# A change to a kernel

A Trainium2 kernel in raw Bass. Each change is traced through the code before it is run; then its result is given, and at the end why.

## The inputs

From the reference program:

~~~python
kernel_name = 'mk_xattn_seq_d2_seqx_r4_7c990b'
~~~

The reference program's inputs, by name, type and shape:

~~~text
x: float32 [8, 256, 512]
ctx_2048: float32 [8, 256, 512]
L0_xattn_theta_w: float32 [128, 256]
L0_xattn_theta_b: float32 [128]
L0_xattn_phi_w: float32 [128, 256]
L0_xattn_phi_b: float32 [128]
L0_xattn_g_w: float32 [128, 256]
L0_xattn_g_b: float32 [128]
L0_xattn_w_w: float32 [256, 128]
L0_xattn_w_b: float32 [256]
L0_xattn_bn_gamma: float32 [256]
L0_xattn_bn_beta: float32 [256]
L0_xattn_bn_mean: float32 [256]
L0_xattn_bn_var: float32 [256]
L1_xattn_ln1_scale: float32 [512]
L1_xattn_ln1_offset: float32 [512]
L1_xattn_wq1: float32 [512, 2048]
L1_xattn_bq1: float32 [2048]
L1_xattn_wk1: float32 [512, 2048]
L1_xattn_bk1: float32 [2048]
L1_xattn_wv1: float32 [512, 2048]
L1_xattn_bv1: float32 [2048]
L1_xattn_wo1: float32 [2048, 512]
L1_xattn_bo1: float32 [512]
L1_xattn_bias_k1: float32 [1, 1, 16, 128]
L1_xattn_bias_v1: float32 [1, 1, 16, 128]
L1_xattn_ln2_scale: float32 [512]
L1_xattn_ln2_offset: float32 [512]
L1_xattn_wq2: float32 [512, 2048]
L1_xattn_bq2: float32 [2048]
L1_xattn_wk2: float32 [512, 2048]
L1_xattn_bk2: float32 [2048]
L1_xattn_wv2: float32 [512, 2048]
L1_xattn_bv2: float32 [2048]
L1_xattn_wo2: float32 [2048, 512]
L1_xattn_bo2: float32 [512]
L1_xattn_bias_k2: float32 [1, 1, 16, 128]
L1_xattn_bias_v2: float32 [1, 1, 16, 128]
L1_xattn_ln_mlp_scale: float32 [512]
L1_xattn_ln_mlp_offset: float32 [512]
L1_xattn_w_fc1: float32 [512, 2048]
L1_xattn_b_fc1: float32 [2048]
L1_xattn_w_fc2: float32 [2048, 512]
L1_xattn_b_fc2: float32 [512]
~~~

## The kernel

This version passes the check below. Parts that the changes do not touch are left out, as marked.

~~~python
import itertools
from contextlib import ExitStack
import numpy as np
import concourse.bass as bass
from concourse import mybir
F32 = mybir.dt.float32
F32R = mybir.dt.float32r
ALU = mybir.AluOpType
ACT = mybir.ActivationFunctionType
AX = mybir.AxisListType
B, TOK, D = 8, 256, 512
CI = 128
H, K, F = 16, 128, 2048
P = 128
EPS = 1e-5
HALVES = 2
CH = D // P
LAYERS = 2
BODIES = H // 2
MBODIES = F // 256
HBODIES = LAYERS * BODIES
NORMS = LAYERS + 1
SCALE = float(1.0 / np.sqrt(np.float32(K)))
CHUNKS = 4
TILES = B * TOK // P
GROUPS = HBODIES // 2
STEPS = HBODIES * CHUNKS
MSTEPS = MBODIES * CHUNKS
ITEMS = 4 * STEPS
RING = 4
PAIRS = CHUNKS // 2
PAIR_TILES = TILES // PAIRS
ROUNDS = PAIRS * GROUPS
B11, B12, B22, B21 = range(4)
T1, T2, T3, T4 = range(4)
T_ORDER = (T1, T3, T2, T4)
P1, P6, P2, P7, P5, P3, P4 = range(7)
C11, C22, C12, C21 = range(4)
KEY_OF = {C11: (0, 0), C12: (0, 1), C21: (1, 0), C22: (1, 1)}
LAST_SUM = {P6: 1, P2: 2, P7: 3, P5: 5, P3: 6, P4: 7}
MADE_BY = {C11: 2, C22: 5, C12: 6, C21: 7}
LAST_SUM_V = {P1: 1, P6: 2, P2: 3, P7: 4, P5: 7, P3: 8, P4: 9}
MADE_BY_V = {C11: 3, C22: 7, C12: 8, C21: 9}
MADE_WITH = {P2: C11, P5: C22, P3: C12, P4: C21}
def sums_before(r, i=0, q=None):
    return 32 * r + (7 * i if q is None else 14 + 9 * q)
PLAIN = ((B11, B22, B21), (B11, B12, B22, B21))
LAST_FORM = ({B11: 2, B12: 3, B22: 5, B21: 7}, {B11: 2, B12: 4, B22: 6, B21: 8})
FORMED_BY = ({T1: 1, T3: 3, T2: 4, T4: 6}, {T1: 1, T3: 3, T2: 5, T4: 7})
def formed_before(p, i):
    return (7 * i, 14 + 8 * i, 30)[p]
def plain_before(p, i):
    return (3 * i, 6 + 4 * i)[p]
JOINT = {1: [("Z", 0, 0, 0)], 2: [("Z", 0, 0, 1), ("Z", 0, 0, 2)], 3: [("Z", 0, 0, 3)],
         4: [("q", 0, 0, 0), ("q", 0, 0, 1)], 5: [("q", 0, 1, 0), ("q", 0, 1, 1), ("L", 0), ("X", 0)],
         6: [("Z", 0, 1, 0), ("Z", 0, 1, 1)], 7: [("Z", 0, 1, 2), ("Z", 0, 1, 3)]}
def opening(p):
    def blocks(i):
        return [("B", p, i, blk) for blk in range(4)]
    first = 4 * p
    out = [("pg", first, 0), ("pg", first, 1)] + blocks(0)
    for b in range(first, first + 4):
        early, more = b == first, b + 1 < first + 4
        out += [("M", b, 0), ("th", b, 0)]
        out += blocks(1) if early else [("pg", b + 1, 0)] if more else []
        out += [("WM", b, 0)]
        out += [("pg", b + 1, 0)] if early else [("pg", b + 1, 1)] if more else []
        out += [("wy", b, 0), ("wy", b, 1)]
        out += [("pg", b + 1, 1)] if early else []
        out += [("t", p, b - first)] if b < first + 2 else []
    return out
def front_order():
    out = []
    for r in range(ROUNDS):
        if r % GROUPS == 0:
            out += opening(r // GROUPS)
        for i in range(2):
            for k in range(7):
                out.append(("K", r, i, k))
                if k == P6 and i == 1:
                    out.append(("C", r, 0, C21))
                elif k == P7:
                    out.append(("C", r, i, C11))
                elif k == P3:
                    out.append(("C", r, i, C22))
                elif k == P4:
                    out.append(("C", r, i, C12))
        out.append(("C", r, 1, C21))
        for q, k in itertools.product(range(2), range(7)) if r + 1 < ROUNDS else ():
            out.append(("V", r, q, k))
            if k in MADE_WITH:
                out.append(("D", r, q, MADE_WITH[k]))
    for t in range(PAIR_TILES):
        out += [("v", t)] + JOINT.get(t, [])
    return out
def norm_at(s):
    for n in range(NORMS):
        c = s - 2 - (n * BODIES * CHUNKS - CHUNKS)
        if 0 <= c < CHUNKS:
            return n, c
    return None
def projection(s, h, half):
    return ("q", s, h, half) if s < STEPS else ("f", s - STEPS, h, half)
def slot_order(s, j):
    item = 4 * s + j
    if j in (0, 2):
        first, second = ([projection(s + 1, j // 2, half)] for half in range(2))
    elif j == 1:
        first, second = ([("w", s - 1, t)] if s else [] for t in (2, 3))
    else:
        first, second = ([("w", s, t)] for t in (0, 1))
    rows = [("Z", *norm_at(s), ch) for ch in range(CH)] if norm_at(s) else None
    out = [("L", item + 1)] if item + 1 < ITEMS else []
    out += [("T", item)] + first
    if rows and j in (1, 3):
        out.append(rows[0 if j == 1 else 3])
    out += [("P", item - 1)] if item else []
    out += second
    if rows and j in (1, 2):
        out.append(rows[j])
    return out
def last_order():
    def f(m, i):
        return [("f", m, i, half) for half in range(2)] if m < MSTEPS else []
    def rows(c):
        return [("Z", LAYERS, c, ch) for ch in range(CH)]
    def mixed(m, c, before):
        out = []
        for t in range(4):
            out += [rows(c)[ch] for ch in before[t]] + [("W", m, t)]
        return out
    out = [("P", ITEMS - 1)] + f(1, 0) + [("w", STEPS - 1, 2), ("w", STEPS - 1, 3)] + f(1, 1)
    out += mixed(0, 2, ((0,), (1,), (2,), (3,))) + f(2, 0) + f(2, 1) + mixed(1, 3, ((), (0, 1), (2,), (3,)))
    for m in range(2, MSTEPS):
        out += f(m + 1, 0) + f(m + 1, 1) + [("W", m, t) for t in range(4)]
    return out
FRONT = front_order()
SLOTS = [(s, j) for s in range(STEPS) for j in range(4)]
EVERYTHING = FRONT + [a for s, j in SLOTS for a in slot_order(s, j)] + last_order()
def numbered(kinds):
    names = {}
    for what, *a in EVERYTHING:
        if what in kinds:
            names.setdefault((what, *(a[:2] if what in "qf" else a)), len(names))
    return names
UNIT = numbered(("B", "K", "V", "v", "Z", "q", "f", "w", "W"))
FREE = numbered(("v", "Z", "q", "f", "w", "W"))
KV = numbered(("C", "D", "v"))
SUMS = sums_before(ROUNDS - 1, q=0)
EDGE = numbered(("C",))
HI = numbered(("q",))
GELU = numbered(("f",))
L0 = numbered(("pg", "th", "M", "WM", "wy"))
TO_V, TO_A = ("pg",), ("th", "M", "WM", "wy")
def l0_taken(unit, by):
    return sum(u[0] in by for u in list(L0)[:L0[unit] + 1])
L0_LAST = list(L0)[-1]
COPIED = {a: n for n, a in enumerate(a for a in FRONT if a[0] == "B" and a[3] == B12 or a[0] == "K" and a[3] == P1)}
UNITS = list(UNIT)
def bass_xattn(nc, x_in, ctx_in, thw, thb, pgw, pgb, www, bncol, wa, wk, wv, wb, hcol, vrow,
               lncol, f1col, orow, out):
    ctx = ExitStack()
    with ctx:
        def sb(name, shape, dt=F32):
            return ctx.enter_context(nc.sbuf_tensor(name, [P, *shape], dt))
        def sem(name):
            return ctx.enter_context(nc.semaphore(name))
        def f(ap):
            return ap.bitcast(F32)
        def region(name, size):
            return sb(name, [size // 4]), nc.sbuf_base - size
        def at(first, size, *tensors):
            made, where = [], first
            for name, shape, dt in tensors:
                made.append(nc.alloc_sbuf_tensor_at(name, [P, *shape], dt, offset=where))
                where += 4 * int(np.prod(shape))
            assert where <= first + size
            return made
        x = sb("x", [TILES, D])
        assert (nc.sbuf_base - 4 * TILES * D) % 64 == 0
        _, r = region("turned_rows", 65536)
        plain = at(r, 32768, ("plain0", [2, CH, 1024], F32R)) + at(r + 32768, 32768, ("plain1", [2, CH, 1024], F32R))
        tform = at(r + 32768, 32768, ("tform0", [2, 4, 2, 512], F32R)) + at(r, 32768, ("tform1", [2, 4, 2, 512], F32R))
        hT = at(r, 65536, *((f"hT{c}", [2, CH, 512], F32R) for c in range(CHUNKS)))
        raw = [sb(f"raw{i}", [CH, 256]) for i in range(2)]
        _, r = region("weights_a", 16384)
        wks, v_s1 = at(r, 16384, ("wks", [2, 7, 2, P], F32R), ("v_s1", [2, 256], F32))
        wqs, wos = at(r, 16384, ("wqs", [2, CH, 256], F32R), ("wos", [2, 2, D], F32R))
        _, r = region("weights_b", 16512)
        wvs_b = at(r, 16384, *((f"wvs_b{k}", [2, 2, 256], F32R) for k in range(4)))
        temps = at(r, 16384, ("temp0", [4, 512], F32), ("temp1", [4, 512], F32))
        (wvs_l,) = at(r, 16384, ("wvs_l", [2, CH, 512], F32R))
        kb1, vb1 = at(r, 8256, ("kb1", [2, 2, 516], F32R)) + at(r + 8256, 8256, ("vb1", [2, 4, 256], F32R))
        wqs_c, wos_c = at(r, 8256, ("wqs_c", [2, CH, 256], F32R)) + at(r + 8256, 8256, ("wos_c", [2, 2, D], F32R))
        _, r = region("staged", 16512)
        (stage,) = at(r, 8256, ("stage", [4, 516], F32))
        early_v = at(r + 8256, 8256, ("early_v0", [CH, 256], F32), ("early_v1", [CH, 256], F32))
        (vt,) = at(r + 8256, 8256, ("vt", [4, 512], F32))
        (PT,) = at(r, 8256, ("PT", [2, 2, 512], F32R))
        (oT,) = at(r + 8256, 8256, ("oT", [2, 2, 512], F32R))
        _, r = region("block_0", 16512)
        kb0, vb0 = at(r, 8256, ("kb0", [2, 2, 516], F32R)) + at(r + 8256, 8256, ("vb0", [2, 4, 256], F32R))
        pg, xb, th, wm, msb = at(r, 16512, ("pg", [4, 256], F32), ("xb", [2, 2, D], F32), ("th", [D], F32),
                                 ("wm", [TOK], F32), ("msb", [P], F32))
        rawv = at(r, 8192, ("rawv0", [CH, 256], F32), ("rawv1", [CH, 256], F32))
        wvs_0 = at(r + 8256, 8256, ("wvs_00", [2, 2, 256], F32R), ("wvs_01", [2, 2, 256], F32R))
        gT = at(r, 8256, ("gT0", [2, 2, 512], F32R)) + at(r + 8256, 8256, ("gT1", [2, 2, 512], F32R))
        _, r = region("queries", 8192)
        (qT,) = at(r, 8192, ("qT", [2, 2, 512], F32R))
        wth, wpg, www_s, pgb_s, v_s2 = at(r, 8192, ("wth", [2, CI], F32), ("wpg", [2, 2 * CI], F32), ("www_s", [TOK], F32),
                                          ("pgb_s", [2 * CI], F32), ("v_s2", [2, 256], F32))
        _, r = region("normalised", 8192)
        (z,) = at(r, 8192, ("z", [4, D], F32))
        ks = at(r, 8192, ("ks0", [4, 2, P], F32), ("ks1", [4, 2, P], F32))
        aff = sb("aff", [2, 512])
        _, r = region("spare", 10240)
        tmp, vb, raw_vb = at(r, 10240, ("tmp", [2, 512], F32), ("vb", [2, 256], F32), ("raw_vb", [2, 2, 256], F32))
        (wvs_s,) = at(r, 4096, ("wvs_s", [2, 2, 256], F32R))
        (wqs_b,) = at(r, 10240, ("wqs_b", [2, CH, 256], F32R))
        _, r = region("probabilities", 4128)
        (probs,) = at(r, 4128, ("probs", [2, 2, 258], F32))
        (us,) = at(r, 4128, ("us", [2, 512], F32))
        brow = sb("brow", [D])
        ident = sb("ident", [P])
# ... lines 225 to 242 left out
        kd = nc.dram_tensor("kd", (HBODIES, CHUNKS, P, 2, 516), F32, kind="Internal").ap()
        vd = nc.dram_tensor("vd", (GROUPS, CHUNKS, P, 2, 4, 256), F32, kind="Internal").ap()
        U = ctx.enter_context(nc.psum_tensor("U", [P, RING, 512], F32))
        S = ctx.enter_context(nc.psum_tensor("S", [P, 2, 512], F32))
        T = ctx.enter_context(nc.psum_tensor("T", [P, 512], F32))
        O = ctx.enter_context(nc.psum_tensor("O", [P, 512], F32))
# ... lines 249 to 273 left out
        def bank(*name):
            return U[:, UNIT[name] % RING, :]
        def l0_bank(*name):
            return (S[:, 0, :], S[:, 1, :], T[:], O[:])[L0[name] % 4]
        def by_batch(ap):
            return ap.rearrange("p (b n) -> p b n", b=2)
        def key_slot(n):
            return by_batch(stage[:, n % 4, :])[:, :, 0:256]
        def bias_columns(n):
            return by_batch(stage[:, n % 4, :])[:, :, 256:258]
        def value_slot(n):
            return stage[:, n % 4, 0:512]
        def value_blocks(r):
            own = early_v if r % GROUPS == 0 else rawv
            return {(1, 1): own[0][:, 0:2], (1, 2): own[0][:, 2:4], (2, 1): own[1][:, 0:2], (2, 2): own[1][:, 2:4]}
        def value_source(r, k):
            a = value_blocks(r)
            return {P1: a[1, 1], P6: v_s2[:], P2: a[1, 2], P7: a[2, 1], P5: v_s1[:], P3: v_s2[:], P4: a[2, 2]}[k]
        def key_blocks(i):
            return {(1, 1): raw[i][:, 0:2, 0:P], (1, 2): raw[i][:, 2:4, 0:P],
                    (2, 1): raw[i][:, 0:2, P:2 * P], (2, 2): raw[i][:, 2:4, P:2 * P]}
        def key_source(i, k):
            a = key_blocks(i)
            s1, s2, s3, s4 = (ks[i][:, j] for j in range(4))
            return {P1: a[1, 1], P6: s2, P2: a[1, 2], P7: s3, P5: s1, P3: s4, P4: a[2, 2]}[k]
        def value_temp(r, k):
            if r % GROUPS:
                return vt[:, k, :]
            return (aff[:, 1, :], us[:, 0, :], us[:, 1, :], aff[:, 0, :])[k]
        def by_tile(ap):
            return ap.rearrange("p (u n) -> p u n", u=2)
        def by_pair(ap):
            return ap.rearrange("p (i n) -> p i n", i=2)
        def columns(c):
            return slice(c * 512, c * 512 + 512)
        def temp(i, form):
            return temps[i][:, form, :]
        def middle(i):
            return us[:, i, :]
        def head_of(r, i, h):
            return 4 * (r % GROUPS) + 2 * i + h
        def item(J):
            return J // 4, (J % 4) // 2, J % 2
        def query_weights(E):
            return wqs if E % 2 == 0 else wqs_b if E < HBODIES else wqs_c
        def output_weights(E):
            return wos_c if E > HBODIES and E % 2 else wos
        def quad(r, i):
            return 2 * r + i
        @block.sync
        def _(sp):
            def load(i, E, src):
                if E:
                    sp.wait_ge(split[i], E)
                else:
                    sp.wait_ge(k_form, 7 * (quad(ROUNDS - 1, i) + 1))
                sp.dma_start(raw[i][:], src).then_inc(raw_in[i], 16)
            def load_o(E):
                load(1, E, wb[E].rearrange("p c (a n) -> p (c a) n", n=256))
            def load_key_weights(r, i):
                if r:
                    sp.wait_ge(k_form, 7 * (quad(r - 1, i) + 1))
                sp.dma_start(raw[i][:], wk[2 * (r % GROUPS) + i]).then_inc(raw_in[i], 16)
# ... lines 337 to 350 left out
            def load_x(b):
                if b == 4:
                    sp.wait_ge(v_form, 7 * GROUPS)
                elif b == 5:
                    sp.wait_ge(unit, UNIT["V", GROUPS - 1, 1, P1] + 1)
                if b > 1:
                    sp.wait_ge(z_x, 2 * (b - 1))
                sp.dma_start(xb[:, b % 2], x_in[b // 2, 2 * (b % 2):2 * (b % 2) + 2].rearrange("t p n -> p t n")).then_inc(x_in_b[b % 2], 16)
            def bias_row(n):
                if n:
                    sp.wait_ge(ln_bias, n * TILES)
                sp.dma_start(brow[:], orow[n].partition_broadcast(P)).then_inc(brow_in, 16)
            def load_k(s):
                if s > 1:
                    sp.wait_ge(logit, 4 * (s - 2) + 4)
                sp.dma_start(f(kbuf[s % 2][:, 1]), kd[s // CHUNKS, s % CHUNKS]).then_inc(k_in[s % 2], 16)
            def load_values(s):
                if s > 1:
                    sp.wait_ge(pv, 4 * (s - 2) + 4)
                sp.dma_start(f(vbuf[s % 2][:, 1]), vd[s // CHUNKS // 2, s % CHUNKS, :, s // CHUNKS % 2]).then_inc(v_in[s % 2], 16)
            def load_chunk(c):
                for t in range(4):
                    sp.dma_start(x[:, 4 * c + t, :], ctx_in[c, t]).then_inc(ctx_in_c[c], 16)
# ... lines 374 to 462 left out
        def _(pool):
# ... lines 464 to 469 left out
            def halve(i, n, hi_part_of, lo_part_of, source):
                pool.wait_ge(raw_in[i], 16 * (ROUNDS + n + 1))
                pool.tensor_copy(hi_part_of, source).then_inc(hi_part, 1)
                casts["done"] += 1
                pool.wait_ge(hi_part, casts["done"])
                pool.tensor_tensor(lo_part_of, source, f(hi_part_of), ALU.subtract).then_inc(split[i], 1)
            def forms_lo(p, i):
                for n, form in enumerate(T_ORDER):
                    pool.wait_ge(t_hi, 8 * p + 4 * i + n + 1)
                    pool.tensor_tensor(tform[p][:, 1, form, i, :], temp(i, form), f(tform[p][:, 0, form, i, :]),
                                       ALU.subtract).then_inc(t_lo, 1)
# ... lines 481 to 493 left out
            def key_form(r, i, k):
                pool.wait_ge(k_cast, 7 * quad(r, i) + k + 1)
                pool.tensor_tensor(wks[:, 1, k], key_source(i, k), f(wks[:, 0, k]), ALU.subtract).then_inc(k_form, 1)
            def value_form(r, k):
                pool.wait_ge(v_cast, 7 * r + k + 1)
                pool.tensor_tensor(wvs[k][:, 1], value_source(r, k), f(wvs[k][:, 0]), ALU.subtract).then_inc(v_form, 1)
                if k == P6:
                    pool.wait_ge(v_form, 7 * r + k + 1)
                    pool.tensor_tensor(v_s2[:], value_blocks(r)[1, 2], v_s2[:], ALU.subtract).then_inc(v_sum4, 1)
            def last_values(i):
                pool.wait_ge(unit, UNIT["V", ROUNDS - 2, 1, P4] + 1)
                to = slice(i * 256, i * 256 + 256)
                pool.wait_ge(rawv_in[i], 16 * ROUNDS)
                pool.tensor_copy(wvs_l[:, 0, :, to], rawv[i][:]).then_inc(hi_part, 1)
                casts["done"] += 1
                pool.wait_ge(hi_part, casts["done"])
                pool.tensor_tensor(wvs_l[:, 1, :, to], rawv[i][:], f(wvs_l[:, 0, :, to]), ALU.subtract).then_inc(split_v[i], 1)
            def value_bias(r):
                if r:
                    pool.wait_ge(summed, sums_before(r))
                pool.wait_ge(vrow_in, 16 * (r + 1))
                pool.tensor_tensor(vb[:], raw_vb[:, :, 0, :], raw_vb[:, :, 1, :], ALU.subtract).then_inc(vb_ready, 1)
                if r == ROUNDS - 1:
                    return
                pool.wait_ge(vb_ready, 2 * r + 1)
                pool.tensor_tensor(vb[:, 1, :], vb[:, 1, :], vb[:, 0, :], ALU.subtract).then_inc(vb_ready, 1)
            def queries(E):
                if E == 0:
                    pool.wait_ge(unit, UNIT["K", ROUNDS - 1, 1, P4] + 1)
                elif E == 1:
                    pool.wait_ge(free, FREE["v", PAIR_TILES - 1] + 1)
                elif E <= HBODIES:
                    pool.wait_ge(unit, UNIT["q", (E - 1) * CHUNKS - 1, 1] + 1)
                elif E == HBODIES + 1:
                    pool.wait_ge(logit, ITEMS)
                else:
                    pool.wait_ge(unit, UNIT["f", (E - 1 - HBODIES) * CHUNKS - 1, 1] + 1)
                w = query_weights(E)
                halve(0, E, w[:, 0], w[:, 1], raw[0][:])
            def outputs(E):
# ... lines 534 to 537 left out
                elif E == HBODIES + 1:
                    pool.wait_ge(pv, ITEMS)
                else:
                    pool.wait_ge(unit, UNIT["W", (E - 1 - HBODIES) * CHUNKS - 1, 3] + 1)
                w = output_weights(E)
                halve(1, E, w[:, 0], w[:, 1], raw[1][:].rearrange("p (c a) n -> p c (a n)", c=2))
            def split_keys(s):
                hi_part_of, lo_part_of = kbuf[s % 2][:, 0], kbuf[s % 2][:, 1]
                pool.wait_ge(k_in[s % 2], 16 * (s // 2 + 1))
                pool.tensor_copy(hi_part_of, f(lo_part_of)).then_inc(k_hi, 1)
                pool.wait_ge(k_hi, s + 1)
                pool.tensor_tensor(lo_part_of, f(lo_part_of), f(hi_part_of), ALU.subtract).then_inc(k_lo, 1)
            def split_values(s):
                hi_part_of, lo_part_of = vbuf[s % 2][:, 0], vbuf[s % 2][:, 1]
                pool.wait_ge(v_in[s % 2], 16 * (s // 2 + 1))
                pool.tensor_copy(hi_part_of, f(lo_part_of)).then_inc(v_hi, 1)
                pool.wait_ge(v_hi, s + 1)
                pool.tensor_tensor(lo_part_of, f(lo_part_of), f(hi_part_of), ALU.subtract).then_inc(v_lo, 1)
            def deviation(n, c):
                own = slice(4 * c, 4 * c + 4)
                pool.wait_ge(ln_eps, CHUNKS * n + c + 1)
                pool.tensor_tensor(rstd[:, own], vpe[:, own], minus_half[:], ALU.pow).then_inc(ln_rstd, 1)
# ... lines 560 to 571 left out
            def add_bias(n, c):
                pool.wait_ge(brow_in, n * 16 + 16)
                first = ("w", n * BODIES * CHUNKS + c, 3) if n < LAYERS else ("W", c, 3)
                pool.wait_ge(free, FREE[first] + 1)
                for t in range(4 * c, 4 * c + 4):
                    pool.tensor_tensor(x[:, t, :], x[:, t, :], brow[:], ALU.add).then_inc(ln_bias, 1)
# ... lines 578 to 615 left out
            for s in range(STEPS):
                E, c, n = s // CHUNKS, s % CHUNKS, s // CHUNKS // BODIES
                first = s - n * BODIES * CHUNKS
                if s + 1 < STEPS:
                    split_keys(s + 1)
                if E and c == 0:
                    outputs(E)
                if s + 1 < STEPS:
                    split_values(s + 1)
                if first == 0:
                    normalise(n, 3)
                if first > BODIES * CHUNKS - CHUNKS:
                    normalise(n + 1, first - (BODIES * CHUNKS - CHUNKS) - 1)
                if c == 0:
                    queries(E + 1)
                if 2 <= first < 2 + CHUNKS:
                    add_bias(n, first - 2)
            outputs(HBODIES)
            deviation(LAYERS, 3)
# ... lines 635 to 643 left out
        def _(pe):
            def product(o, lhs, rhs, start, stop):
                pe.matmul(o, lhs[0], rhs[0], start=start, stop=False)
                pe.matmul(o, lhs[0], rhs[1], start=False, stop=False)
                return pe.matmul(o, lhs[1], rhs[0], start=False, stop=stop)
            def parts(t, *ix):
                return t[(slice(None), 0, *ix)], t[(slice(None), 1, *ix)]
# ... lines 651 to 662 left out
            def take(*name):
                if UNIT[name] >= RING:
                    await_bank(*UNITS[UNIT[name] - RING])
                return bank(*name)
            def blocks(p, i, blk):
                c, ch = {B11: (0, 0), B12: (1, 0), B22: (1, 2), B21: (0, 2)}[blk]
                turned_context(take("B", p, i, blk), 2 * p + c, ch + i).then_inc(unit, 1)
            def turned_context(o, c, ch):
                if c == 0:
                    pe.wait_ge(ctx_first, 16)
                pe.wait_ge(ctx_in_c[c], 64 if c else 16)
                for t in range(4):
                    mm = pe.transpose(o[:, t * P:t * P + P], x[:, 4 * c + t, ch * P:ch * P + P], ident[:])
                return mm
# ... lines 677 to 711 left out
            def last_values(t):
                if t == 0:
                    for i in range(2):
                        pe.wait_ge(split_v[i], 1)
                o = take("v", t)
                for ch in range(CH):
                    mm = product(o, parts(plain[1], ch, slice(t * P, t * P + P)), parts(wvs_l, ch, slice(0, 512)), ch == 0, ch == CH - 1)
                mm.then_inc(unit, 1)
            def rows(n, c, ch):
                if ch == 0:
                    pe.wait_ge(ln_z, n * TILES + 4 * c + 4)
                o = take("Z", n, c, ch)
                for t in range(4):
                    mm = pe.transpose(o[:, t * P:t * P + P], z[:, t, ch * P:ch * P + P], ident[:])
                mm.then_inc(unit, 1)
            def projected(what, s, h, half):
                c = s % CHUNKS
                E = s // CHUNKS + (HBODIES if what == "f" else 0)
# ... lines 730 to 741 left out
            def output(what, s, t):
                E = s // CHUNKS + (HBODIES if what == "W" else 0)
                if s % CHUNKS == 0 and t == 0:
                    pe.wait_ge(split[1], E + 1)
                if what == "w" and t in (0, 2):
                    pe.wait_ge(o_done, 4 * s + t + 2)
                if what == "W" and t == 0:
                    pe.wait_ge(free, FREE["f", s, 1] + 1)
                o = take(what, s, t)
                src = oT if what == "w" else gT[s % 2]
                for h in range(2):
                    mm = product(o, parts(src, h, slice(t * P, t * P + P)), parts(output_weights(E), h, slice(0, D)), h == 0, h == 1)
                mm.then_inc(unit, 1)
            def logits(J):
                s, b, h = item(J)
                if b == 0:
                    pe.wait_ge(free, FREE["q", s, h] + 1)
# ... lines 759 to 769 left out
            def turn(J):
                pe.wait_ge(prob, J + 1)
                if J:
                    pe.wait_ge(pt, J)
                for tt in range(2):
                    for qt in range(2):
                        at_ = (2 * tt + qt) * P
                        mm = pe.transpose(T[:, at_:at_ + P], probs[:, J % 2, qt, tt * P:tt * P + P], ident[:])
                mm.then_inc(turned, 1)
            def weighted(J):
                s, b, h = item(J)
                pe.wait_ge(pt, J + 1)
                if J:
# ... lines 783 to 833 left out
            for what, *a in EVERYTHING:
# ... lines 835 to 842 left out
                elif what == "Z":
                    rows(*a)
                elif what in ("q", "f"):
                    projected(what, *a)
                elif what in ("w", "W"):
                    output(what, *a)
                elif what == "L":
                    logits(*a)
# ... lines 851 to 857 left out
        def _(act):
# ... lines 859 to 893 left out
            def forms(p, i):
                for form in T_ORDER:
                    act.wait_ge(formed, formed_before(p, i) + FORMED_BY[p][form])
                    act.activation(tform[p][:, 0, form, i, :], temp(i, form), ACT.Copy).then_inc(t_hi, 1)
            def key_cast(r, i, k):
                n = quad(r, i)
                if n:
                    pe_done = UNIT["K", (n - 1) // 2, (n - 1) % 2, k] + 1
                    act.wait_ge(unit, pe_done)
                act.wait_ge(raw_in[i], 16 * (r + 1))
                if k not in (P1, P2, P4):
                    act.wait_ge(s_form, 4 * n + 4)
                act.activation(wks[:, 0, k], key_source(i, k), ACT.Copy).then_inc(k_cast, 1)
# ... lines 907 to 919 left out
            def first_product(r, i):
                n = quad(r, i)
                act.wait_ge(unit, UNIT["K", r, i, P1] + 1)
                if n % (2 * GROUPS) == 0:
                    act.wait_ge(z_x, TILES // 2 * (r // GROUPS + 1))
                else:
                    act.wait_ge(summed, sums_before(r, 0) + 2 if i else sums_before(r - 1, q=1) + 3)
                act.activation(aff[:, 1, :], bank("K", r, i, P1), ACT.Copy).then_inc(copied, 1)
# ... lines 928 to 931 left out
                    if start:
                        value_cast(r, k)
                    elif k < 2 and r < ROUNDS - 1:
                        value_cast(r, (P3, P4)[k])
                elif what == "V" and not end:
                    if i == 0:
                        key_cast(r + 1, 0, k)
                    elif k < 5 and r + 1 < ROUNDS - 1:
                        value_cast(r + 1, k)
            def bias_of_keys(r, i, o):
                n = KV["C", r, i, o]
                at_ = head_of(r, i, KEY_OF[o][0])
                if n >= 4:
                    act.wait_ge(sent[n % 4], 16 * (n // 4))
                act.activation(bias_columns(n), hc[:, 2, at_:at_ + 1].unsqueeze(2).to_broadcast([P, 2, 2]), ACT.Copy).then_inc(edged, 1)
            def rows(n, c, ch):
                k = (n * CHUNKS + c) * CH + ch
                act.wait_ge(unit, UNIT["Z", n, c, ch] + 1)
                if k > 1:
                    former = [u for u in UNIT if u[0] == "Z"][k - 2]
                    act.wait_ge(free, FREE[former] + 1)
                else:
                    act.wait_ge(z_x, TILES)
                    act.wait_ge(summed, SUMS)
                col = n * CH + ch
                act.activation(hT[c][:, 0, ch, :], bank("Z", n, c, ch), ACT.Identity, bias=lnc[:, 1, col:col + 1],
                               scale=lnc[:, 0, col:col + 1]).then_inc(ln_hi, 1)
                act.wait_ge(ln_hi, k + 1)
                act.activation(aff[:, k % 2, :], f(hT[c][:, 0, ch, :]), ACT.Identity, bias=lnn[:, col:col + 1]).then_inc(ln_affine, 1)
            def queries(s, h):
                at_ = 2 * (s // CHUNKS) + h
                act.wait_ge(unit, UNIT["q", s, h] + 1)
                if s and h == 0:
                    act.wait_ge(logit, 4 * s - 1)
                elif s:
                    act.wait_ge(logit, 4 * s)
                act.activation(qT[:, 0, h, :], bank("q", s, h), ACT.Identity, bias=hc[:, 0, at_:at_ + 1]).then_inc(hi, 1)
            def hidden(m, i):
                at_ = 2 * (m // CHUNKS) + i
                act.wait_ge(unit, UNIT["f", m, i] + 1)
                if m:
                    act.wait_ge(free, FREE["f", m - 1, i] + 1)
                act.activation(tmp[:, i, :], bank("f", m, i), ACT.Gelu, bias=f1c[:, at_:at_ + 1]).then_inc(gelu, 1)
                if m > 1 and i == 0:
                    act.wait_ge(unit, UNIT["W", m - 2, 3] + 1)
                elif m == 0 and i == 0:
                    act.wait_ge(logit, ITEMS - 4)
                elif m == 1 and i == 0:
                    act.wait_ge(pv, ITEMS - 4)
                act.wait_ge(gelu, GELU["f", m, i] + 1)
                act.activation(gT[m % 2][:, 0, i, :], tmp[:, i, :], ACT.Copy).then_inc(g_hi, 1)
            def exponentials(J):
                r = J % 2
                act.wait_ge(least, J + 1)
                for qt in range(2):
                    ins = act.activation(probs[:, r, qt, 0:257], S[:, qt, 0:257], ACT.Exp, bias=nm[:, r, qt:qt + 1],
                                         scale=-1.0, accum_out=sums[:, r, qt:qt + 1])
                ins.then_inc(exped, 1)
            def divided(J):
                r = J % 2
                act.wait_ge(inverse, J + 1)
                for qt in range(2):
                    ins = act.activation(probs[:, r, qt, 0:256], probs[:, r, qt, 0:256], ACT.Copy, scale=rs[:, r, qt:qt + 1])
                ins.then_inc(prob, 1)
            def turned_hi(J):
                act.wait_ge(turned, J + 1)
                if J > 1:
                    act.wait_ge(pv, J - 1)
                else:
                    for i in range(4):
                        act.wait_ge(sent[i], 16 * len(KV) // 4)
                act.activation(PT[:, J % 2, 0, :], T[:], ACT.Copy).then_inc(pt_hi, 1)
            def weighted_hi(J):
                s, b, h = item(J)
                act.wait_ge(pv, J + 1)
                at_ = 2 * (s // CHUNKS) + h
                act.activation(oT[:, 0, h, b * 256:b * 256 + 256], O[:, 0:256], ACT.Identity,
                               bias=hc[:, 3, at_:at_ + 1]).then_inc(o_hi, 1)
            for what, *a in FRONT:
                if what == "K":
                    if a[2] == P1:
                        first_product(*a[:2])
                    casts_beside(what, *a)
                elif what == "V":
                    casts_beside(what, *a)
                elif what == "C":
                    bias_of_keys(*a)
                elif what == "B":
                    blocks(*a)
                elif what == "Z":
                    rows(*a)
                elif what == "q":
                    if a[2] == 1:
                        queries(*a[:2])
                elif what == "L":
                    exponentials(0)
                elif what == "X":
                    divided(0)
                elif what in TO_A:
                    first_attention(what, *a)
                elif what == "t":
                    forms(*a)
                    for k in range(7 if a[1] else 0):
                        key_cast(GROUPS * a[0], 0, k)
            for s, j in SLOTS:
                J = 4 * s + j
                if j % 2 and s + 1 < STEPS:
                    queries(s + 1, j // 2)
                elif j % 2:
                    hidden(0, j // 2)
                turned_hi(J)
                if J + 1 < ITEMS:
                    exponentials(J + 1)
                z_of = norm_at(s)
                if z_of and j > 1:
                    rows(*z_of, j - 1)
                if J:
                    weighted_hi(J - 1)
                if J + 1 < ITEMS:
                    divided(J + 1)
                if z_of and j in (1, 3):
                    rows(*z_of, 0 if j == 1 else 3)
            for what, *a in last_order():
                if what == "P":
                    weighted_hi(*a)
                elif what == "Z":
                    rows(*a)
                elif what == "f" and a[2] == 1:
                    hidden(*a[:2])
        @block.vector
        def _(dve):
            dve.wait_ge(consts_in, 16 * 5)
            dve.tensor_scalar(bnt[:, 0, :], bnc[:, 3, :], EPS, None, ALU.add).then_inc(bn_step, 1)
            dve.tensor_scalar(hc[:, 0, :], hc[:, 0, :], -SCALE, None, ALU.mult).then_inc(negated, 1)
            dve.tensor_scalar(lnc[:, :, 0:LAYERS * CH], lnc[:, :, 0:LAYERS * CH], -SCALE, None, ALU.mult).then_inc(negated, 1)
            dve.wait_ge(negated, 2)
            dve.tensor_scalar(lnn[:], lnc[:, 1, :], -1.0, None, ALU.mult).then_inc(negated, 1)
            def batch_norm():
                dve.wait_ge(bn_rstd, 1)
                dve.tensor_tensor(bns[:, 0, :], bnc[:, 0, :], bnt[:, 1, :], ALU.mult).then_inc(bn_step, 1)
                dve.tensor_tensor(bnt[:, 2, :], bnc[:, 4, :], bnc[:, 2, :], ALU.subtract).then_inc(bn_step, 1)
                dve.wait_ge(bn_step, 3)
                dve.tensor_tensor(bnt[:, 2, :], bnt[:, 2, :], bns[:, 0, :], ALU.mult).then_inc(bn_step, 1)
                dve.wait_ge(bn_step, 4)
                dve.tensor_tensor(bns[:, 1, :], bnt[:, 2, :], bnc[:, 1, :], ALU.add).then_inc(bn_ready, 1)
            def tile_stats(t):
                dve.bn_stats(stats[:, t % 4, :], x[:, t, :]).then_inc(ln_stats, 1)
            def moments(n, c):
                for t in range(4 * c, 4 * c + 4):
                    dve.wait_ge(ln_stats, n * TILES + t + 1)
                    dve.bn_aggr(mv[:, t, :], stats[:, t % 4, :]).then_inc(ln_mv, 1)
                dve.wait_ge(ln_mv, n * TILES + 4 * c + 4)
                dve.tensor_scalar(vpe[:, 4 * c:4 * c + 4], mv[:, 4 * c:4 * c + 4, 1], EPS, None, ALU.add).then_inc(ln_eps, 1)
            def first_norm(p, n):
                if n < TILES // 2:
                    dve.wait_ge(z_x, TILES // 2 * (p + 1))
                    tile_stats(TILES // 2 * p + n)
                    if n % 4 == 3:
                        moments(0, 2 * p + n // 4)
            def normalise(n, c, own=range(4)):
                dve.wait_ge(ln_rstd, CHUNKS * n + c + 1)
                if (n, c) != (0, 0):
                    dve.wait_ge(unit, UNIT["Z", n, c - 1, CH - 1] + 1)
                else:
                    dve.wait_ge(k_form, 7 * 2 * ROUNDS)
                for t in own:
                    t += 4 * c
                    dve.tensor_scalar(z[:, t % 4, :], x[:, t, :], mv[:, t, 0:1], rstd[:, t:t + 1],
                                      ALU.subtract, ALU.mult).then_inc(ln_z, 1)
            def first_attention(what, b, part):
                name = (what, b, part)
                o = l0_bank(*name)
                if what == "pg":
                    if b == 4 and part == 0:
                        dve.wait_ge(v_form, 7 * GROUPS)
                    if b == 0 and part == 0:
                        dve.wait_ge(l0_b, 16)
                    dve.wait_ge(z_unit, L0[name] + 1)
                    dve.tensor_tensor(pg[:, 2 * part:2 * part + 2, :], o.rearrange("p (a n) -> p a n", a=2),
                                      pgb_s[:].unsqueeze(1).to_broadcast([P, 2, 256]), ALU.add).then_inc(z_free_v, 1)
                elif what == "wy":
                    k = 2 * b + part
                    dve.wait_ge(z_free_a, l0_taken(name, TO_A))
                    dve.tensor_tensor(x[:, k, :], aff[:, part, :], xb[:, b % 2, part, :], ALU.add).then_inc(z_x, 1)
            def blocks(p, i, blk):
                base = formed_before(p, i)
                o = {b: bank("B", p, i, b) for b in range(4)}
                def after_hi(b):
                    dve.wait_ge(b_hi, plain_before(p, i) + PLAIN[p].index(b) + 1)
                def plain_lo(b):
                    c, ch = {B11: (0, 0), B12: (1, 0), B22: (1, 2), B21: (0, 2)}[b]
                    dve.tensor_tensor(plain[p][:, 1, ch + i, columns(c)], o[b], f(plain[p][:, 0, ch + i, columns(c)]),
                                      ALU.subtract).then_inc(formed, 1)
                dve.wait_ge(unit, UNIT["B", p, i, blk] + 1)
                if blk == B12:
                    if p:
                        dve.wait_ge(unit, UNIT["V", GROUPS - 1, 1, P4] + 1)
                    after_hi(B11)
                    dve.wait_ge(copied, COPIED["B", p, i, B12] + 1)
                    dve.tensor_tensor(temp(i, T1), middle(i), o[B11], ALU.subtract).then_inc(formed, 1)
                    plain_lo(B11)
                elif blk == B22:
                    after_hi(B22)
                    dve.tensor_tensor(temp(i, T3), o[B22], middle(i), ALU.subtract).then_inc(formed, 1)
                    if B12 in PLAIN[p]:
                        after_hi(B12)
                        plain_lo(B12)
                    dve.wait_ge(formed, base + FORMED_BY[p][T1])
                    dve.tensor_tensor(temp(i, T2), o[B22], temp(i, T1), ALU.subtract).then_inc(formed, 1)
                    plain_lo(B22)
                elif blk == B21:
                    after_hi(B21)
                    dve.wait_ge(formed, base + FORMED_BY[p][T2])
                    dve.tensor_tensor(temp(i, T4), temp(i, T2), o[B21], ALU.subtract).then_inc(formed, 1)
                    plain_lo(B21)
            def products(r, i, k):
                n = sums_before(r, i)
                o = bank("K", r, i, k)
                u2, u3, u4, first = us[:, 0, :], us[:, 1, :], aff[:, 0, :], aff[:, 1, :]
                def key(to, left, right, op):
                    at_ = head_of(r, i, KEY_OF[to][0])
                    slot = KV["C", r, i, to]
                    if slot >= 4:
                        dve.wait_ge(sent[slot % 4], 16 * (slot // 4))
                    dve.scalar_tensor_tensor(out=key_slot(slot), in0=by_batch(left), scalar=hc[:, 1, at_:at_ + 1],
                                             in1=by_batch(right), op0=ALU.add, op1=op).then_inc(summed, 1)
# ... lines 1158 to 1163 left out
                if k == P6:
                    if n:
                        dve.wait_ge(summed, n)
                    dve.wait_ge(copied, COPIED["K", r, i, P1] + 1)
                    dve.tensor_tensor(u2, first, o, ALU.add).then_inc(summed, 1)
                elif k == P2:
                    key(C11, first, o, ALU.add)
                elif k == P7:
                    dve.wait_ge(summed, n + 1)
# ... lines 1173 to 1195 left out
            def last_values(t):
                n = KV["v", t]
                if t == 0:
                    dve.wait_ge(vb_ready, 2 * ROUNDS - 1)
                dve.wait_ge(sent[n % 4], 16 * (n // 4))
                dve.wait_ge(unit, UNIT["v", t] + 1)
                dve.tensor_tensor(value_slot(n), bank("v", t), vb[:].rearrange("p a n -> p (a n)"), ALU.add).then_inc(free, 1)
            def values(r, q, k):
                n = sums_before(r, q=q)
                o = bank("V", r, q, k)
                first, u2, u3, u4 = (value_temp(r, j) for j in range(4))
                def row(i):
                    return vb[:, i, :].unsqueeze(1).to_broadcast([P, 2, 256])
                def value(to, left, right, op):
                    slot = KV["D", r, q, to]
                    dve.wait_ge(sent[slot % 4], 16 * (slot // 4))
                    dve.tensor_tensor(value_slot(slot), left, right, op).then_inc(summed, 1)
                dve.wait_ge(unit, UNIT["V", r, q, k] + 1)
                if k == P1:
                    if q == 0:
                        dve.wait_ge(vb_ready, 2 * r + 2)
                    dve.wait_ge(summed, n)
                    dve.tensor_tensor(by_tile(first), by_tile(o), row(0), ALU.add).then_inc(summed, 1)
                elif k == P6:
                    dve.wait_ge(summed, n + 1)
                    dve.tensor_tensor(u2, first, o, ALU.add).then_inc(summed, 1)
                elif k == P2:
                    value(C11, first, o, ALU.add)
                elif k == P7:
                    dve.wait_ge(summed, n + 2)
                    dve.tensor_tensor(u3, u2, o, ALU.add).then_inc(summed, 1)
                    dve.wait_ge(summed, n + 4)
                    dve.tensor_tensor(by_tile(u3), by_tile(u3), row(1), ALU.add).then_inc(summed, 1)
                elif k == P5:
                    dve.tensor_tensor(u4, u2, o, ALU.add).then_inc(summed, 1)
                    dve.wait_ge(summed, n + 5)
                    value(C22, u3, o, ALU.add)
                elif k == P3:
                    dve.wait_ge(summed, n + 6)
                    value(C12, u4, o, ALU.add)
                else:
                    value(C21, u3, o, ALU.subtract)
            def rows(n, c, ch):
                k = (n * CHUNKS + c) * CH + ch
                col = n * CH + ch
                dve.wait_ge(ln_affine, k + 1)
                dve.scalar_tensor_tensor(out=hT[c][:, 1, ch, :], in0=bank("Z", n, c, ch), scalar=lnc[:, 0, col:col + 1],
                                         in1=aff[:, k % 2, :], op0=ALU.mult, op1=ALU.subtract).then_inc(free, 1)
            def queries(s, h):
                at_ = 2 * (s // CHUNKS) + h
                dve.wait_ge(hi, HI["q", s, h] + 1)
                dve.scalar_tensor_tensor(out=qT[:, 1, h, :], in0=bank("q", s, h), scalar=hc[:, 0, at_:at_ + 1],
                                         in1=f(qT[:, 0, h, :]), op0=ALU.add, op1=ALU.subtract).then_inc(free, 1)
            def hidden(m, i):
                dve.wait_ge(g_hi, GELU["f", m, i] + 1)
                dve.tensor_tensor(gT[m % 2][:, 1, i, :], tmp[:, i, :], f(gT[m % 2][:, 0, i, :]), ALU.subtract).then_inc(free, 1)
            def output(what, s, t):
                tile = 4 * (s % CHUNKS) + t
                if t == 0 and what == "w" and s % (BODIES * CHUNKS) // CHUNKS == 1:
                    dve.wait_ge(ln_bias, s // (BODIES * CHUNKS) * TILES + 4 * (s % CHUNKS) + 4)
                if t == 0 and what == "W" and s // CHUNKS == 1:
                    dve.wait_ge(ln_bias, LAYERS * TILES + 4 * (s % CHUNKS) + 4)
                dve.wait_ge(unit, UNIT[what, s, t] + 1)
                dve.tensor_tensor(x[:, tile, :], x[:, tile, :], bank(what, s, t), ALU.add).then_inc(free, 1)
            def stats_of(s, t):
                dve.wait_ge(free, FREE["w", s, t] + 1)
                tile_stats(4 * (s % CHUNKS) + t)
            def least_of(J):
                dve.wait_ge(logit, J + 1)
                dve.tensor_reduce(nm[:, J % 2, :], S[:, :, 0:257], AX.X, ALU.min).then_inc(least, 1)
            def inverted(J):
                dve.wait_ge(exped, J + 1)
                dve.reciprocal(rs[:, J % 2, :], sums[:, J % 2, :]).then_inc(inverse, 1)
            def turned_lo(J):
                dve.wait_ge(pt_hi, J + 1)
                dve.tensor_tensor(PT[:, J % 2, 1, :], T[:], f(PT[:, J % 2, 0, :]), ALU.subtract).then_inc(pt, 1)
            def weighted_lo(J):
                s, b, h = item(J)
                to = slice(b * 256, b * 256 + 256)
                at_ = 2 * (s // CHUNKS) + h
                dve.wait_ge(o_hi, J + 1)
                dve.scalar_tensor_tensor(out=oT[:, 1, h, to], in0=O[:, 0:256], scalar=hc[:, 3, at_:at_ + 1],
                                         in1=f(oT[:, 0, h, to]), op0=ALU.add, op1=ALU.subtract).then_inc(o_done, 1)
            for k, (what, *a) in enumerate(FRONT):
                if k == 0:
                    batch_norm()
                if what == "K":
                    r, i, product_of = a
                    products(*a)
                    if r % GROUPS == 0 and (i, product_of) == (0, P1):
                        for n in range(3):
                            value_sums(r, n)
                elif what == "B":
                    blocks(*a)
                elif what == "V":
                    r, q, product_of = a
                    values(*a)
                    if r % GROUPS == 1:
                        first_norm(r // GROUPS, 7 * q + product_of)
                    if (r + 1) % GROUPS and r + 1 < ROUNDS - 1 and q == 0 and product_of in (P6, P7, P3):
                        value_sums(r + 1, (P6, P7, P3).index(product_of))
                elif what == "v":
                    if a[0] == 0:
                        normalise(0, 0, (2, 3))
                    last_values(*a)
                elif what == "Z":
                    rows(*a)
                    if tuple(a) == (0, 0, CH - 1):
                        normalise(0, 1, (2, 3))
                elif what == "q":
                    if a[2] == 1:
                        queries(*a[:2])
                elif what == "L":
                    least_of(0)
                elif what == "X":
                    inverted(0)
                elif what in ("pg", "wy"):
                    first_attention(what, *a)
            for s, j in SLOTS:
                J = 4 * s + j
                z_of, z_former, measured = norm_at(s), norm_at(s - 1), norm_at(s + 1) if s else None
                if j == 0 and s:
                    if z_former:
                        rows(*z_former, 3)
                    output("w", s - 1, 1)
                elif j == 2 and s:
                    output("w", s - 1, 3)
                if J + 1 < ITEMS:
                    least_of(J + 1)
                if j % 2 and s + 1 < STEPS:
                    queries(s + 1, j // 2)
                elif j % 2:
                    hidden(0, j // 2)
                turned_lo(J)
                if j == 1 and s:
                    output("w", s - 1, 2)
                elif j == 3 and not z_of:
                    output("w", s, 0)
                if J + 1 < ITEMS:
                    inverted(J + 1)
                if z_of and j > 1:
                    rows(*z_of, j - 1)
                if J:
                    weighted_lo(J - 1)
                if z_of and j == 1:
                    rows(*z_of, 0)
                if z_of and j == 3:
                    output("w", s, 0)
                if measured and s > 1:
                    for t in ((0, 1), (2,), (3,), ())[j]:
                        stats_of(s - 1, t)
                    if j == 2:
                        moments(*measured)
            rows(*norm_at(STEPS - 1), 3)
            output("w", STEPS - 1, 1)
            for what, *a in last_order():
                if what == "P":
                    weighted_lo(*a)
                elif what == "Z":
                    rows(*a)
                    if tuple(a) == (LAYERS, CHUNKS - 2, CH - 1):
                        normalise(LAYERS, CHUNKS - 1)
                elif what == "f" and a[2] == 1:
                    hidden(*a[:2])
                elif what in ("w", "W"):
                    output(what, *a)
                    if (what, *a) == ("w", STEPS - 1, 3):
                        for t in range(4):
                            stats_of(STEPS - 1, t)
                        moments(LAYERS, CHUNKS - 1)
def _laid_out(i):
    a = {k.replace("L0_xattn_", "").replace("L1_xattn_", "L1"): np.ascontiguousarray(v) for k, v in i.items()}
    def col(vec):
        return vec.reshape(-1, P).T
    def heads(*vecs):
        c = col(np.concatenate([v.reshape(-1) for v in vecs]))
        return np.concatenate([c, c[:, :2]], 1)
    def in_groups(w):
        return w.reshape(CH, P, -1, 256).transpose(2, 1, 0, 3)
    def out_groups(w):
        return w.reshape(-1, 2, P, D).transpose(0, 2, 1, 3)
    def both(name):
        return [a[f"L1{name}1"], a[f"L1{name}2"]]
    q = np.concatenate([in_groups(w) for w in both("wq")] + [in_groups(a["L1w_fc1"])])
    k, v = (np.concatenate([in_groups(w) for w in both(s)]) for s in ("wk", "wv"))
    vr = np.stack([np.concatenate([r.reshape(-1) for r in both(s)]).reshape(HBODIES, 256) for s in ("bv", "bias_v")], 1)
    tiles = (HALVES * 2, 4, P, D)
    lns = [[a[f"L1ln{n}_{s}"] for n in ("1", "2", "_mlp")] for s in ("scale", "offset")]
    return {
        "x_in": a["x"].reshape(tiles),
        "ctx_in": a["ctx_2048"].reshape(tiles),
        "thw": a["theta_w"].T.reshape(2, P, CI).transpose(1, 0, 2),
        "thb": col(a["theta_b"]),
        "pgw": np.concatenate([a["phi_w"].T, a["g_w"].T], 1).reshape(2, P, 2 * CI).transpose(1, 0, 2),
        "pgb": np.concatenate([a["phi_b"], a["g_b"]]),
        "www": a["w_w"].T,
        "bncol": np.stack([col(a[s]) for s in ("bn_gamma", "bn_beta", "bn_mean", "bn_var", "w_b")], 1),
        "wa": np.concatenate([q, q[:1]]),
        "wk": np.concatenate([k, k[:1]]),
        "wv": np.concatenate([v, v[:1]]),
        "wb": np.concatenate([out_groups(w) for w in both("wo")] + [out_groups(a["L1w_fc2"])]),
        "hcol": np.stack([heads(*both(s)) for s in ("bq", "bk", "bias_k", "bias_v")], 1),
        "vrow": np.concatenate([vr, vr[:1]]),
        "lncol": np.stack([np.concatenate([col(x) for x in r], 1) for r in lns], 1),
        "f1col": col(a["L1b_fc1"]),
        "orow": np.stack([*both("bo"), a["L1b_fc2"]]),
    }
def kernel(**inputs):
    import concourse.bacc as bacc
    from concourse.bass_utils import run_bass_kernel_spmd
    nc = bacc.Bacc("TRN2", target_bir_lowering=False, num_devices=1)
    arrays = {k: np.ascontiguousarray(v) for k, v in _laid_out(inputs).items()}
    args = [nc.dram_tensor(k, v.shape, mybir.dt.from_np(v.dtype), kind="ExternalInput").ap() for k, v in arrays.items()]
    out = nc.dram_tensor("out", (HALVES * 2, 4, P, D), F32, kind="ExternalOutput").ap()
    bass_xattn(nc, *args, out)
    r = run_bass_kernel_spmd(nc, [arrays], core_ids=[0])
    return r.results[0]["out"].reshape(B, TOK, D)
~~~

## The check

Each version is built for the chip and then run in the instruction-level simulator with its race detector on. The run must end, and the outputs must be finite and agree with the reference within bounds. A version can fail by a data race, a semaphore race, a deadlock, NaN or inf, wrong values, a read of memory that it has not written, or a refusal by the build. The simulator fills memory that was never written with NaN and refuses most reads of bytes that still belong to an earlier tile.

## Change 1, to the kernel above

~~~diff
--- before.py
+++ after.py
@@ -111,7 +111,7 @@
         first, second = ([("w", s, t)] for t in (0, 1))
     rows = [("Z", *norm_at(s), ch) for ch in range(CH)] if norm_at(s) else None
     out = [("L", item + 1)] if item + 1 < ITEMS else []
-    out += [("T", item)] + first
+    out += first + [("T", item)]
     if rows and j in (1, 3):
         out.append(rows[0 if j == 1 else 3])
     out += [("P", item - 1)] if item else []
@@ -1039,9 +1039,9 @@
                     queries(s + 1, j // 2)
                 elif j % 2:
                     hidden(0, j // 2)
-                turned_hi(J)
                 if J + 1 < ITEMS:
                     exponentials(J + 1)
+                turned_hi(J)
                 z_of = norm_at(s)
                 if z_of and j > 1:
                     rows(*z_of, j - 1)
@@ -1314,31 +1314,31 @@
             for s, j in SLOTS:
                 J = 4 * s + j
                 z_of, z_former, measured = norm_at(s), norm_at(s - 1), norm_at(s + 1) if s else None
+                if J + 1 < ITEMS:
+                    least_of(J + 1)
                 if j == 0 and s:
                     if z_former:
                         rows(*z_former, 3)
                     output("w", s - 1, 1)
                 elif j == 2 and s:
+                    if z_of:
+                        rows(*z_of, 0)
                     output("w", s - 1, 3)
-                if J + 1 < ITEMS:
-                    least_of(J + 1)
                 if j % 2 and s + 1 < STEPS:
                     queries(s + 1, j // 2)
                 elif j % 2:
                     hidden(0, j // 2)
-                turned_lo(J)
                 if j == 1 and s:
                     output("w", s - 1, 2)
                 elif j == 3 and not z_of:
                     output("w", s, 0)
                 if J + 1 < ITEMS:
                     inverted(J + 1)
+                turned_lo(J)
                 if z_of and j > 1:
                     rows(*z_of, j - 1)
                 if J:
                     weighted_lo(J - 1)
-                if z_of and j == 1:
-                    rows(*z_of, 0)
                 if z_of and j == 3:
                     output("w", s, 0)
                 if measured and s > 1:
~~~

### Trace

1. Hunks in order.
- `slot_order`: `T(item)` moves behind the first projection or output unit. Touches PSUM T, U ring, `turned`.
- Scalar slot loop: `exponentials(J+1)` moves ahead of `turned_hi(J)`. Touches S, probs, PT, `exped`, `pt_hi`.
- Vector slot loop: `least_of(J+1)` moves to the head and `turned_lo(J)` moves behind `inverted(J+1)`. `rows(*z_of, 0)` moves from the `j == 1` tail into the `elif j == 2 and s:` branch. Touches nm, rs, PT, hT low part, `least`, `pt`, `free`.

2. Does the PE reorder disturb numbering? T is in none of the `numbered(...)` kinds, and the order of q, w and Z is unchanged. UNIT and FREE keep their values. Banks remain `UNIT % 4`.

3. Do the T moves race? `turn(J)` waits `prob >= J+1` and, for J > 0, `pt >= J`. `turned_hi(J)` waits `turned >= J+1`, and `turned_lo(J)` waits `pt_hi >= J+1`. All are counted per item, so moving them keeps the protection of T. On Scalar, `exponentials(J+1)` needs `least >= J+2`, and Vector's `least_of(J+1)` now heads its slot, waiting for `logit >= J+2`. It writes probs half (J+1)%2, while turn(J) reads half J%2. The former reader, turn(J-1), finished before `turned_hi(J-1)`, which is earlier on Scalar. Closed.

4. Is S safe? `exponentials(J+1)` reads S after logits(J+1) and the reduction. The S overwrite is guarded inside `logits`, whose middle is left out. Nothing printed shows it guarded by `pt`.

5. Is `rows(*z_of, 0)` executed as often as before? `norm_at(s)` for n=0 gives c = s-2-(0-4) = s+2.
- s=0: c=2, so norm_at(0) = (0, 2), a real row slot.
- s=1: c=3, norm_at(1) = (0, 3).
- s=2: c=4, and n=1 gives -28: None.
- s=28..31: (1, 0)..(1, 3).
The old line `if z_of and j == 1` ran at s=0. The new one sits under `elif j == 2 and s`, false for s=0. The PE still issues `Z,0,2,0` in slot (0,1), and Scalar still runs its `rows(*z_of, 0)` there. The tail `z_of and j > 1` gives Vector rows 1 and 2, and the next slot gives row 3. Row 0 of chunk 2 is never taken by Vector.

6. What does that leave? `hT[2][:, 1, 0, :]` is never written as the low part; it retains older bytes from turned_rows. Also one `free` increment is lost for good; the printed code increments `free` only on Vector.

7. Does the order otherwise match FREE? From slot 0, FREE reads q(1,0), Z0, Z1, q(1,1), Z2, w(0,0), Z3, w(0,1). Vector now performs q(1,0), Z1, q(1,1), Z2, w(0,0), Z3, w(0,1). Every count after q(1,0) is one low. At s=1 the order q(2,0), w(0,2), Z0, w(0,3), Z1, q(2,1) still matches, so the deficit stays one.

8. Does it stop at once? Scalar row 2 of s=0 waits `free >= FREE[Z,0,2,0] + 1`; Z1's increment meets it. L(5) needs `FREE[q,1,1] + 1`; Z2's increment meets it. In a middle trip, L(4s+5) is met with the help of w(s,0). Bank waits are in the left-out `await_bank`; each probably gets the next Vector increment. The slack lets these consumers continue, later rather than earlier, so no race follows from the deficit.

9. Is there a wait with no later increment to help? `stats_of(s, t)` is a Vector wait on Vector's own counter: `dve.wait_ge(free, FREE["w", s, t] + 1)`. It first runs with `measured and s > 1`. norm_at(s+1) is (1,0) for s=29, so slot (29,0) runs t=0 and t=1 of `stats_of(28, t)`. Before it, Vector issued `output("w", 28, 1)`, and no projection work falls in j=0. The highest possible `free` is then FREE[w,28,1], one below the wait for t=1. For t=0, the increment of w(28,1) suffices. For t=1 the next increment lies behind the wait on the same queue. Vector stands for ever; the other engines then starve.

10. Could the missing low part report first? The stale bytes were written in the front phase, and q products with chunk 2 would be slightly or grossly off, but the output is compared only at the end of a run. If those old values blew up into inf, E would precede, yet the bytes come from finite splits or rows of the plain and T forms. They are not unwritten.

11. Forecast: the dropped `rows(0, 2, 0)` at s=0 leaves `free` one short, and Vector blocks on itself no later than slot (29,0), on every schedule. Wrong values are masked by that stop. A deadlock is expected.

Verdict before the run: it deadlocks (chance of passing: 2 in 100).

### Result

The version read memory that it had not written, or went out of bounds.

~~~text
RuntimeError: Attempt to read data for sbuf tensor hT2_55 (id: 14) accessed memory that's potentially conflicting with
  - plain1_50 (line 175, 
~~~

## Trying a fix

Steps 5 and 6 already found this: Vector never runs `rows(0, 2, 0)`. The message names its target: `hT2_55` is read where `plain1_50`, at the same offset `r + 32768`, still owns the bytes. The check refuses stale bytes before step 9's stop. The message is cut after line 175.

~~~diff
--- before.py
+++ after.py
@@ -1321,8 +1321,9 @@
                         rows(*z_former, 3)
                     output("w", s - 1, 1)
-                elif j == 2 and s:
+                elif j == 2:
                     if z_of:
                         rows(*z_of, 0)
-                    output("w", s - 1, 3)
+                    if s:
+                        output("w", s - 1, 3)
                 if j % 2 and s + 1 < STEPS:
                     queries(s + 1, j // 2)
~~~

Slot (0, 2) now writes `hT[2][:, 1, 0, :]` and restores the missing `free` increment. Vector's order becomes q(1,0), Z0, Z1, q(1,1), matching `FREE`; later steps keep Z0 before w(s-1,3). The Z2 unit reuses the bank of Z0, which slot 2 frees without needing Z2. The remaining risk is the left-out guard of S in `logits`, or another race among the moved T and softmax steps. The counts that are printed support those moves. Chance of passing: 87 in 100.

The patched version passed the check.

The run confirms that the dropped row was the fault; the patched version was not run on a chip. The patch cures it and gives up nothing: the moves of T, the softmax steps and row 0 all stay. "The Z2 unit reuses the bank of Z0" is false at `s = 0`: `Z2` comes three units after `Z0` there and reuses the bank of `q(1, 0)`, freed in slot 1. No other printed place needs mending.

## Why change 1 failed

The deciding rule is in the check's text: most reads of bytes that still belong to an earlier tile are refused, and this one was. Before the change, `if z_of and j == 1:` had no condition on `s`, so Vector wrote the low part in slot (0, 1), before the read. A chip would be harmed too: by the code, stale high parts of the context would enter the products as a low part.

The trace in hindsight. Steps 5 and 6 found the true fault. Step 5 misnumbered the later rows: for n=1, c is `s - 30`, so `norm_at` gives (1, 0) to (1, 3) at `s = 30..33`, not 28..31; step 9 uses the right value. Step 10 then misjudged how it shows. It said "the output is compared only at the end of a run" and "They are not unwritten". Both statements are true, but the step drew from them that bytes written under another name pass the check, which refused this read at once. Step 11's "Wrong values are masked by that stop" and its forecast of a deadlock rest on that mistake.

Ordering the two consequences would have settled the forecast. `slot_order(1, 0)` issues the first projection of `s = 2`, which takes chunk 2, while the self-wait of step 9 is reached only in slot (29, 0). Step 8 had already argued that later increments let consumers continue, so the read comes first. The lines of `projected` that read `hT[c]` are left out, as is the bank wait in `await_bank`; the message, which names `hT2_55`, bears out that the read was reached.

The count in step 9 holds by the printed lines: after `output("w", 28, 1)` the total is one short of `FREE["w", 28, 1] + 1`. That stop is a second consequence of the same omission, which the failing run did not reach. The patched version does not have it.

To carry over. When a moved call lands under a new condition, check every trip that the condition excludes, the first one included, for a skipped call. If its destination overlays an older tensor, place the first read of the missing bytes in time before ranking a later deadlock above it.
